# Routed expert layer, causal attention, then a second routed expert layer

A Trainium2 kernel in raw Bass, and a series of changes to it. Each change is traced through the code, then its result is given.

The kernel normalises 2,048 tokens, routes each to one of eight experts with room for 320 tokens, runs causal attention over four batches of 512 tokens, and then routes through the experts again. Gpsimd scatters normalised rows into `disp`, the sync engine loads them per expert into `XE`, and after two matmul layers gpsimd scatters the results into `ytok`, from which they are gathered into `G` and added to `X`. The tensor engine writes eight PSUM banks, `sc[0]` to `sc[3]`, `pj0`, `pj1`, `cx` and `tT`, which routing, attention and the expert layers use in turn. The vector engine does the statistics, the routing and the additions, and the scalar engine the activations and copies. Each engine runs its own program, and counted semaphores such as `idx_ready`, `scattered`, `xe_in0` and `xe_ready` order them.

## The inputs

The reference program's inputs, by name, type and shape:

~~~text
L0_attn_states: float32 [4, 512, 128]
L0_attn_Wq: float32 [128, 1024]
L0_attn_bq: float32 [1024]
L0_attn_Wk: float32 [128, 1024]
L0_attn_bk: float32 [1024]
L0_attn_Wv: float32 [128, 1024]
L0_attn_bv: float32 [1024]
L0_attn_Wo: float32 [1024, 128]
L0_attn_bo: float32 [128]
L0_ffn_gate_w: float32 [8, 128]
L0_ffn_w1: float32 [8, 128, 512]
L0_ffn_b1: float32 [8, 512]
L0_ffn_w2: float32 [8, 512, 128]
L0_ffn_b2: float32 [8, 128]
~~~

## The kernel

This version passes the check below. Parts that the changes do not touch are left out, as marked.

~~~python
from contextlib import ExitStack
import numpy as np
import concourse.bass as bass
from concourse import mybir
F32 = mybir.dt.float32
F16 = mybir.dt.float16
BF16 = mybir.dt.bfloat16
U32 = mybir.dt.uint32
ALU = mybir.AluOpType
ACT = mybir.ActivationFunctionType
X_AXIS = mybir.AxisListType.X
ABSMAX = bass.bass_isa.ReduceOp.max
P = 128
NTOK = 2048
NT = 16
GT = 4
NG = NT // GT
GN = GT * P
FIRST = ((0, 4), (4, 4), (8, 8))
NS = len(FIRST)
ROW = P + 1
E = 8
CAP = 320
SLOTS = E * CAP
DFF = 512
FT = DFF // P
NPAIR = 8
HD = 64
EPS = 1e-5
NEG = -30000.0
LN_PSHIFT = float(np.log(16.0))
ROUTE_STEPS = 13
KOFF = [0, 512, 1024, 896]
CHUNKS = [(0, 512, [0]), (512, 512, [1, 3]), (1024, 256, [2])]
ORDER = [(c, h) for c in range(3) for h in range(2)]
POOL_LOWS = [(0, 0), (0, 1), (2, 0), (2, 1)]
V_LOWS = [(1, 0), (1, 1)]
X_STATS, X_APPLY, X_TURN = {0: 2, 1: 3}, {0: 1, 1: 2, 2: 3}, {1: 1, 2: 2, 3: 3}
B1_COL, BQ_COL, BK_COL, BO_COL, GW_COL, ROWS = 0, 32, 40, 48, 49, 57
class Steps:
    def __init__(self, eng, sem, base, total):
        self.eng, self.sem, self.base, self.total, self.k = eng, sem, base, total, 0
    def done(self, ins):
        self.k += 1
        ins.then_inc(self.sem, 1)
        self.eng.wait_ge(self.sem, self.base + self.k)
    def end(self):
        assert self.k == self.total, (self.k, self.total)
def macaron(nc, x_d, wq, bq, wk, bk, wv, bv, wo, bo, gate_w, w1, b1, w2, b2, out):
    ctx = ExitStack()
    with ctx:
        def sb(name, shape, dt):
            return ctx.enter_context(nc.sbuf_tensor(name, shape, dt))
        def bank(name):
            return ctx.enter_context(nc.psum_tensor(name, [P, 512], F32))
        def sem(name):
            return ctx.enter_context(nc.semaphore(name))
        disp = [nc.dram_tensor(f"disp{k}", [SLOTS + NTOK, ROW], F32, kind="Internal").ap() for k in range(2)]
        ytok = [nc.dram_tensor(f"ytok{k}", [NTOK + SLOTS, P], F32, kind="Internal").ap() for k in range(2)]
# ... lines 60 to 62 left out
        X = sb("X", [P, NT, P], F32)
        XN = sb("XN", [P, NT, ROW], F32)
        xa = sb("xa", [P, GT, P], F32)
        G = sb("G", [P, NT, P], F32)
        xT = sb("xT", [P, NT * P], F32)
        XH = sb("XH", [P, NT * P], F16)
        XL = sb("XL", [P, NT * P], F16)
        Wf = sb("Wf", [P, 4096], F32)
        WH = sb("WH", [P, 4096], F16)
        WL = sb("WL", [P, 4096], F16)
# ... lines 73 to 76 left out
        RT = sb("RT", [P, ROWS], F32)
# ... lines 78 to 118 left out
        XE = [sb(f"XE{u}", [P, 3, ROW], F32) for u in range(2)]
# ... lines 120 to 125 left out
        Y = [sb(f"Y{u}", [P, 3, P], F32) for u in range(2)]
        am = sb("am", [P, 8], F32)
        Tq = [sb(f"Tq{u}", [P, GN], F32) for u in range(2)]
        Tk = [sb(f"Tk{u}", [P, GN], F32) for u in range(2)]
        Vh = [sb(f"Vh{u}", [P, GT, 2, HD + 1], F16) for u in range(2)]
        Vl = [sb(f"Vl{u}", [P, GT, 2, HD], F16) for u in range(2)]
        Pf = [[sb(f"Pf{h}", [P, 1280], F32) for h in range(2)], [Wf[:, 1280 * h:1280 * (h + 1)] for h in range(2)]]
        Tv = [sb("Tv", [P, GN], F32), Wf[:, 2560:2560 + GN]]
        Ph = [[sb(f"Ph{u}{h}", [P, 1280], F16) for h in range(2)] for u in range(2)]
        Pl = [[sb(f"Pl{u}{h}", [P, 1280], F16) for h in range(2)] for u in range(2)]
        bvr, bvt, bvu = Pf[0][0][:, 0:1024], Ph[0][0][:, 0:1024].bitcast(BF16), Ph[0][1][:, 0:1024].bitcast(BF16)
        rden = [sb(f"rden{h}", [P, GT], F32) for h in range(2)]
        cn = [sb(f"cn{u}", [P, GT, P], F32) for u in range(2)]
        CT = sb("CT", [P, NPAIR, GN], F32)
        yT = sb("yT", [P, GN], F32)
        sc = [bank(f"sc{i}") for i in range(4)]
        pj0, pj1, cx, tT = bank("pj0"), bank("pj1"), bank("cx"), bank("tT")
        hbank = sc
        names = """w_in rows_in b2_in bv_in slots_empty consts bvs_zero bv_zero pool_const rt_ps rt_ready
            carry0 stat_step scale_step var_ready rs_pow xn_ready xa_ready xa_ps xt_ps xt_ready
            logit_ps dl_ready el_ready mask_ready rank_ps rank_read route_step nearly idx_ready scattered
            w1_in0 w1_in1 w2_in0 w2_in1 xe_in0 xe_in1 xe_ps xe_ready h_ps h_ready y_ps y_ready y_sc0 y_sc1
            kept combined passed amax amax_all wscale bv_ready w_split w_ready
            q_ps k_ps v_ps tq tk tv v_hi v_lo
            s_ps exp_done p_hi p_lo_v p_lo_p ctx_ps rden_ready ctxn ct_ps ct_ready wo_ps yt yt_ps x_added
            x_hi x_lo out_done""".split()
        S = {n: sem(n) for n in names}
        w1_in, w2_in = [S["w1_in0"], S["w1_in1"]], [S["w2_in0"], S["w2_in1"]]
        xe_in, y_sc = [S["xe_in0"], S["xe_in1"]], [S["y_sc0"], S["y_sc1"]]
        half = lambda h: slice(HD * h, HD * h + HD)
        gsem = [sem(f"gathered{g}") for g in range(NG)]
        x_in = [sem(f"x_in{k}") for k in range(NS)]
        block = ctx.enter_context(nc.Block())
        def low_part(s, h, c):
            done, lows = ("p_lo_p", POOL_LOWS) if (c, h) in POOL_LOWS else ("p_lo_v", V_LOWS)
            return S[done], len(lows) * s + lows.index((c, h)) + 1
        def score_bank(h, c):
            return sc[2 * h + (c == 1)]
        @block.sync
        def _(sp):
            def load_w1(e, u):
                sp.dma_start(W1[u][:], w1[bass.ds(e, 1), :, :].rearrange("a d f -> (a d) f")).then_inc(w1_in[u], 16)
            def load_w2(e, u):
                sp.dma_start(W2[u][:], w2[bass.ds(e, 1), :, :].rearrange("a (t p) d -> p (a t) d", p=P)).then_inc(w2_in[u], 16)
            def load_tokens(e, u, phase):
                d = disp[phase]
                sp.dma_start(XE[u][:, 0:2, :], d[bass.ds(e * CAP, 2 * P), :].rearrange("(p j) d -> p j d", j=2)).then_inc(xe_in[u], 16)
                sp.dma_start(XE[u][0:CAP - 2 * P, 2, :], d[bass.ds(e * CAP + 2 * P, CAP - 2 * P), :]).then_inc(xe_in[u], 16)
            def fill(phase):
                sp.dma_start(disp[phase][0:SLOTS, :].rearrange("(p j) d -> p j d", p=P), empty[:]).then_inc(S["slots_empty"], 16)
                sp.dma_start(ytok[phase][0:NTOK, :].rearrange("(p j) d -> p j d", p=P), empty[:, 0:NT, 0:P]).then_inc(S["slots_empty"], 16)
            for k, (t0, tiles) in enumerate(FIRST):
                sp.dma_start(X[:, t0:t0 + tiles, :], x_v[:, t0:t0 + tiles, :]).then_inc(x_in[k], 16)
            for phase in range(2):
                if phase:
                    sp.wait_ge(S["y_ps"], E)
                else:
                    sp.wait_ge(S["consts"], 2)
                    fill(0)
                for u in range(2):
                    load_w1(u, u)
                    load_w2(u, u)
                if phase:
                    fill(1)
                sp.wait_ge(S["scattered"], 16 * NT * (phase + 1))
                load_tokens(0, 0, phase)
                load_tokens(1, 1, phase)
                n0 = E * phase
                def first_layer(e, u):
                    sp.wait_ge(S["xe_ready"], n0 + e + 1)
                    load_tokens(e + 2, u, phase)
                    sp.wait_ge(S["h_ps"], FT * (n0 + e + 1))
                    load_w1(e + 2, u)
                def second_layer(e, u):
                    sp.wait_ge(S["y_ps"], n0 + e + 1)
                    load_w2(e + 2, u)
                first_layer(0, 0)
                with sp.Fori(0, E // 2 - 2) as ee:
                    first_layer(2 * ee + 1, 1)
                    second_layer(2 * ee, 0)
                    first_layer(2 * ee + 2, 0)
                    second_layer(2 * ee + 1, 1)
                first_layer(E - 3, 1)
                second_layer(E - 4, 0)
                second_layer(E - 3, 1)
                for u in range(2):
                    sp.wait_ge(y_sc[u], 48 * (E // 2) * (phase + 1))
                for g in range(NG):
                    sp.dma_start(G[:, GT * g:GT * g + GT, :], y_v[phase][:, GT * g:GT * g + GT, :]).then_inc(gsem[g], 16)
            with sp.Fori(0, NG) as g:
                sp.wait_ge(S["combined"], NG + 1 + g)
                sp.dma_start(out_v[:, bass.ds(GT * g, GT), :], X[:, bass.ds(GT * g, GT), :]).then_inc(S["out_done"], 16)
            sp.wait_ge(S["out_done"], 16 * NG)
        @block.gpsimd
        def _(pool):
            pool.memset(mhalf[:], -0.5)
            pool.memset(identf[:], 0.0).then_inc(S["pool_const"], 1)
            pool.memset(identb[:], 0.0).then_inc(S["pool_const"], 1)
            pool.memset(onesb[:], 1.0).then_inc(S["pool_const"], 1)
            pool.memset(maskn[:], 0.0).then_inc(S["pool_const"], 1)
            pool.memset(lower[:], 1.0).then_inc(S["pool_const"], 1)
            pool.wait_ge(S["pool_const"], 5)
            for m in (identf, identb):
                pool.affine_select(out=m[:], in_=m[:], compare_op=ALU.not_equal, fill=1.0, base=0,
                                   pattern=[[-1, P]], channel_multiplier=1)
            pool.affine_select(out=maskn[:], in_=maskn[:], compare_op=ALU.is_ge, fill=NEG, base=0,
                               pattern=[[1, P]], channel_multiplier=-1)
            pool.affine_select(out=lower[:], in_=lower[:], compare_op=ALU.is_ge, fill=0.0, base=0,
                               pattern=[[1, P]], channel_multiplier=-1)
            pool.iota(pick[:], [[-1, E]], base=E, channel_multiplier=0, allow_small_or_imprecise_dtypes=True)
            pool.iota(ebase[:], [[CAP, E]], base=-1, channel_multiplier=0, allow_small_or_imprecise_dtypes=True)
            pool.iota(tok[:], [[P, NT]], base=SLOTS, channel_multiplier=1, allow_small_or_imprecise_dtypes=True)
            pool.iota(number[:], [[P, NT]], base=0, channel_multiplier=1)
            pool.memset(pshift[:], LN_PSHIFT).then_inc(S["consts"], 1)
            pool.memset(empty[:], 0.0).then_inc(S["pool_const"], 1)
            pool.wait_ge(S["pool_const"], 6)
            pool.iota(empty[:, :, P:ROW].bitcast(U32), [[1, SLOTS // P], [1, 1]], base=NTOK,
                      channel_multiplier=SLOTS // P).then_inc(S["consts"], 1)
            def inv_std(n, k0, tiles):
                a = slice(k0, k0 + tiles)
                pool.wait_ge(S["var_ready"], n + 1)
                pool.tensor_tensor(r0[:, a], ve[:, a], mhalf[:, a], ALU.pow).then_inc(S["rs_pow"], 1)
            def dispatch(n, phase, k0, tiles):
                pool.wait_ge(S["idx_ready"], n + 1)
                pool.sem_inc(S["passed"], 1)
                for t in range(k0, k0 + tiles):
                    if n == NS - 1 and t == NT - 1:
                        pool.sem_inc(S["nearly"], 1)
                    pool.indirect_dma_start(disp[phase], bass.IndirectOffsetOnAxis(ap=idx[:, t:t + 1], axis=0),
                                            XN[:, t, :], None).then_inc(S["scattered"], 16)
            def experts(phase):
                with pool.Fori(0, E // 2) as ee:
                    for u in range(2):
                        pool.wait_ge(S["y_ready"], E * phase + 2 * ee + u + 1)
                        pool.sem_inc(S["passed"], 1)
                        for j in range(3):
                            m = min(P, CAP - P * j)
                            pool.indirect_dma_start(ytok[phase], bass.IndirectOffsetOnAxis(ap=who[u][0:m, j:j + 1], axis=0),
                                                    Y[u][0:m, j, :], None).then_inc(y_sc[u], 16)
            for k, (t0, tiles) in enumerate(FIRST):
                inv_std(k, t0, tiles)
            pool.memset(bvf[:], 0.0).then_inc(S["bv_zero"], 1)
            pool.memset(bvs[:], 0.0).then_inc(S["bvs_zero"], 1)
            for u in range(2):
                pool.memset(Vh[u][:, :, :, HD:HD + 1], 1.0)
            pool.wait_ge(S["slots_empty"], 32)
            for k, (t0, tiles) in enumerate(FIRST):
                dispatch(k, 0, t0, tiles)
            pool.wait_ge(S["amax"], 1)
            pool.partition_all_reduce(am[:, 1:2], am[:, 0:1], P, ABSMAX).then_inc(S["amax_all"], 1)
            experts(0)
            def low(dst, src, hi, done):
                pool.tensor_tensor(dst, src, hi, ALU.subtract).then_inc(done, 1)
            def v_low(i, u):
                pool.wait_ge(S["v_hi"], i + 1)
                low(Vl[u][:], Tv[u][:].rearrange("p (t h d) -> p t h d", t=GT, h=2), Vh[u][:, :, :, 0:HD], S["v_lo"])
            def p_low(s, u):
                for c, h in POOL_LOWS:
                    a, n, _ = CHUNKS[c]
                    pool.wait_ge(S["p_hi"], 6 * s + 2 * c + h + 1)
                    low(Pl[u][h][:, a:a + n], Pf[u][h][:, a:a + n], Ph[u][h][:, a:a + n], S["p_lo_p"])
            def step(b, r, score=True, between=None):
                i, u = NPAIR * b + r, r % 2
                if between:
# ... lines 290 to 293 left out
            def batch_inv_std(b):
                inv_std(NS + NG + b, 0, GT)
            def batch_dispatch(b):
                dispatch(NS + b, 1, 0, GT)
            inv_std(NS, 0, GT)
            inv_std(NS + 1, 0, GT)
            for r in range(NPAIR):
                step(0, r, score=r > 0)
                if r in X_STATS:
                    inv_std(NS + X_STATS[r], 0, GT)
            pool.wait_ge(S["slots_empty"], 64)
            for r in range(NPAIR):
                step(1, r)
                if r == 4:
                    batch_inv_std(0)
            for b in range(2, NG):
                for r in range(NPAIR):
                    step(b, r, between=(lambda: batch_dispatch(b - 2)) if r == 3 else None)
                    if r == 4:
                        batch_inv_std(b - 1)
            step(NG, 0)
            batch_dispatch(NG - 2)
            batch_inv_std(NG - 1)
            batch_dispatch(NG - 1)
            pool.sem_inc(S["nearly"], 1)
            experts(1)
        @block.scalar
        def _(act):
            act.sem_inc(S["yt"], 1)
            act.sem_inc(S["ct_ready"], 1)
            act.dma_start(rows[B1_COL:B1_COL + 32, :], b1.rearrange("e (t p) -> (e t) p", p=P)).then_inc(S["rows_in"], 16)
            act.dma_start(rows[BQ_COL:BQ_COL + 8, :], bq.rearrange("(r p) -> r p", p=P)).then_inc(S["rows_in"], 16)
            act.dma_start(rows[BK_COL:BK_COL + 8, :], bk.rearrange("(r p) -> r p", p=P)).then_inc(S["rows_in"], 16)
            act.dma_start(rows[BO_COL:BO_COL + 1, :], bo.rearrange("(r p) -> r p", p=P)).then_inc(S["rows_in"], 16)
            act.dma_start(rows[GW_COL:GW_COL + 8, :], gate_w).then_inc(S["rows_in"], 16)
            act.dma_start(b2bc[:], b2.rearrange("e d -> (e d)").partition_broadcast(P)).then_inc(S["b2_in"], 16)
            act.wait_ge(S["rt_ps"], 1)
            act.activation(RT[:], pj0[:, 0:ROWS], ACT.Copy).then_inc(S["rt_ready"], 1)
            for k, w in enumerate((wq, wk, wv)):
                act.dma_start(Wf[:, 1024 * k:1024 * (k + 1)], w).then_inc(S["w_in"], 16)
            act.dma_start(Wf[:, 3072:4096].rearrange("p (r d) -> p r d", d=P), wo.rearrange("(r p) d -> p r d", p=P)).then_inc(S["w_in"], 16)
            def experts(phase):
                with act.Fori(0, E // 2) as ee:
                    for u in range(2):
                        for ft in range(FT):
                            k = FT * (2 * ee + u) + ft
                            act.wait_ge(S["h_ps"], FT * E * phase + k + 1)
                            act.activation(hT[u][:, ft, :], hbank[ft][:, 0:CAP], ACT.Relu,
                                           bias=RT[:, bass.ds(B1_COL + k, 1)]).then_inc(S["h_ready"], 1)
            def copy_xt(n, g, ps):
                act.wait_ge(S["xt_ps"], n + 1)
                act.activation(xT[:, GN * g:GN * g + GN], ps[:], ACT.Copy).then_inc(S["xt_ready"], 1)
            def exp_logits(n, k0, tiles):
                act.wait_ge(S["dl_ready"], n + 1)
                act.activation(el[:, k0:k0 + tiles], dl[:, k0:k0 + tiles], ACT.Exp).then_inc(S["el_ready"], 1)
            def split_x(g):
                act.wait_ge(S["xa_ps"], g + 1)
                act.activation(XH[:, GN * g:GN * g + GN], tT[:], ACT.Copy).then_inc(S["x_hi"], 1)
# ... lines 352 to 365 left out
            def tanh_qk(i, r):
                u = r % 2
                act.wait_ge(S["q_ps"], i + 1)
                if not (isinstance(i, int) and i < 2):
                    act.wait_ge(S["s_ps"], 6 * (i - 1))
                act.activation(Tq[u][:], pj0[:], ACT.Tanh, bias=RT[:, BQ_COL + r:BQ_COL + r + 1], scale=unscale).then_inc(S["tq"], 1)
                act.wait_ge(S["k_ps"], i + 1)
                act.activation(Tk[u][:], pj1[:], ACT.Tanh, bias=RT[:, BK_COL + r:BK_COL + r + 1], scale=unscale).then_inc(S["tk"], 1)
            def tanh_v(i, u):
                act.wait_ge(S["v_ps"], i + 1)
                if not (isinstance(i, int) and i < 2):
                    act.wait_ge(S["v_lo"], i - 1)
                act.activation(Tv[u][:], pj0[:], ACT.Tanh, scale=unscale).then_inc(S["tv"], 1)
# ... lines 379 to 384 left out
            def exps(s, u, c):
                a, n, _ = CHUNKS[c]
                for h in range(2):
                    act.wait_ge(S["s_ps"], 6 * s + 2 * c + h + 1)
                    if not (isinstance(s, int) and s < 2):
                        act.wait_ge(*low_part(s - 2, h, c))
                    act.activation(Pf[u][h][:, a:a + n], score_bank(h, c)[:, 0:n], ACT.Exp, scale=0.125,
                                   bias=pshift[:]).then_inc(S["exp_done"], 1)
            def copy_ct(t, r):
                act.wait_ge(S["ct_ps"], t + 1)
                act.activation(CT[:, r, :], tT[:], ACT.Copy).then_inc(S["ct_ready"], 1)
            def out_tanh(b, ps):
                act.wait_ge(S["wo_ps"], b + 1)
                act.activation(yT[:], ps[:], ACT.Tanh, bias=RT[:, BO_COL:BO_COL + 1]).then_inc(S["yt"], 1)
            def step(b, r, project=True, score=True, turn=True, between=None):
                i, u = NPAIR * b + r, r % 2
                if project:
# ... lines 402 to 414 left out
                    v_high(i - 1, 1 - u)
            for r in range(NPAIR):
                step(0, r, score=r > 0, turn=r > 2, between=(lambda: split_x(X_TURN[r])) if r in X_TURN else None)
            for b in range(1, NG):
                between = {3: lambda: out_tanh(b - 1, tT), 6: lambda: copy_xt(NG - 1 + b, 0, tT),
                           7: lambda: exp_logits(NS - 1 + b, 0, GT)}
                for r in range(NPAIR):
                    step(b, r, between=between.get(r))
            step(NG, 0, project=False)
            copy_ct(NPAIR * NG - 2, NPAIR - 2)
            copy_ct(NPAIR * NG - 1, NPAIR - 1)
            out_tanh(NG - 1, pj1)
            copy_xt(2 * NG - 1, 0, tT)
            exp_logits(NS - 1 + NG, 0, GT)
            experts(1)
        @block.tensor
        def _(pe):
            mm = nc.tensor.matmul
            def keep_busy(count):
                for _ in range(count):
                    mm(cx[:].rearrange("p (t n) -> p t n", t=GT), onesb[:], lower[:].unsqueeze(1).broadcast_to([P, GT, P]),
                       start=True, stop=True)
            def transpose_group(src, ps, done):
                for t in range(GT):
                    last = nc.tensor.transpose(ps[:, P * t:P * t + P], src[:, t, 0:P], identf[:])
                last.then_inc(done, 1)
            def logits(g, at, ps, done):
                for t in range(GT):
                    o = E * (GT * at + t)
                    last = mm(ps[:, o:o + E], xT[:, P * (GT * g + t):P * (GT * g + t) + P], RT[:, GW_COL:GW_COL + E],
                              start=True, stop=True)
                if done:
                    last.then_inc(S["logit_ps"], 1)
            def rank_tokens(n, k0, tiles, ps):
                pe.wait_ge(S["mask_ready"], n + 1)
                mm(ps[:, 0:tiles * E], lower[:], mask[:, k0:k0 + tiles, :].rearrange("p t e -> p (t e)"), start=True, stop=False)
                for t in range(tiles - 1):
                    mm(ps[:, E * (t + 1):tiles * E].rearrange("p (t e) -> p t e", e=E), onesb[:],
                       mask[:, k0 + t:k0 + t + 1, :].broadcast_to([P, tiles - 1 - t, E]), start=False, stop=t == tiles - 2)
                for t in range(tiles):
                    last = mm(ps[:, tiles * E:(tiles + 1) * E], onesb[:], mask[:, k0 + t, :], start=t == 0, stop=t == tiles - 1)
                last.then_inc(S["rank_ps"], 1)
            def experts(phase):
                def tokens(n, u, cnt):
                    pe.wait_ge(xe_in[u], 32 * (cnt + 1))
                    nc.tensor.transpose(tT[:, 0:P], XE[u][:, 0, 0:P], identf[:])
                    nc.tensor.transpose(tT[:, P:2 * P], XE[u][:, 1, 0:P], identf[:])
                    m = CAP - 2 * P
                    nc.tensor.transpose(tT[:, 2 * P:CAP], XE[u][0:m, 2, 0:P], identf[0:m, 0:m]).then_inc(S["xe_ps"], 1)
                def hidden(n, u, cnt, first=False):
                    pe.wait_ge(w1_in[u], 16 * (cnt + 1))
                    pe.wait_ge(S["xe_ready"], n + 1)
                    for ft in range(FT):
                        if not first:
                            pe.wait_ge(S["h_ready"], FT * (n - 1) + ft + 1)
                        mm(hbank[ft][:, 0:CAP], W1[u][:, P * ft:P * ft + P], xeT[:], start=True, stop=True).then_inc(S["h_ps"], 1)
                def outputs(n, u, cnt):
                    pe.wait_ge(w2_in[u], 16 * (cnt + 1))
                    ybank = (pj0, pj1)[u]
                    for j, m in enumerate((P, P, CAP - 2 * P)):
                        for ft in range(FT):
                            if j == 0:
                                pe.wait_ge(S["h_ready"], FT * n + ft + 1)
                            last = mm(ybank[0:m, P * j:P * j + P], hT[u][:, ft, P * j:P * j + m], W2[u][:, ft, :],
                                      start=ft == 0, stop=ft == FT - 1)
                    last.then_inc(S["y_ps"], 1)
                n0, c0 = E * phase, E // 2 * phase
                tokens(n0, 0, c0)
                hidden(n0, 0, c0, first=True)
                tokens(n0 + 1, 1, c0)
                with pe.Fori(0, E // 2 - 1) as ee:
                    for u in range(2):
                        n = n0 + 2 * ee + u
                        hidden(n + 1, 1 - u, c0 + ee + u)
                        tokens(n + 2, u, c0 + ee + 1)
                        outputs(n, u, c0 + ee)
                hidden(n0 + E - 1, 1, c0 + E // 2 - 1)
                outputs(n0 + E - 2, 0, c0 + E // 2 - 1)
                pe.wait_ge(S["y_ready"], n0 + E - 2)
                outputs(n0 + E - 1, 1, c0 + E // 2 - 1)
# ... lines 495 to 497 left out
            pe.wait_ge(S["rt_ready"], 1)
            lbank, rbank = (pj0, cx, sc[2]), (pj1, sc[3], tT)
            def turn_first(g):
                pe.wait_ge(S["xn_ready"], g + 1)
                if g >= 2:
                    pe.wait_ge(S["xt_ready"], g - 1)
                transpose_group(XN[:, GT * g:GT * g + GT], sc[g % 2], S["xt_ps"])
            def first_logits(g, k):
                t0, tiles = FIRST[k]
                pe.wait_ge(S["xt_ready"], g + 1)
                logits(g, g - t0 // GT, lbank[k], GT * (g + 1) == t0 + tiles)
            turn_first(0)
            first_logits(0, 0)
            turn_first(1)
            first_logits(1, 1)
            rank_tokens(0, *FIRST[0], rbank[0])
            turn_first(2)
            turn_first(3)
            first_logits(2, 2)
            rank_tokens(1, *FIRST[1], rbank[1])
            first_logits(3, 2)
            rank_tokens(2, *FIRST[2], rbank[2])
            pe.wait_ge(S["nearly"], 1)
            keep_busy(15)
            experts(0)
            def norm_x(g):
                pe.wait_ge(S["xa_ready"], g + 1)
                if g:
                    pe.wait_ge(S["x_lo"], g)
                transpose_group(xa, tT, S["xa_ps"])
            pe.wait_ge(S["var_ready"], NS + 1)
            keep_busy(7)
            norm_x(0)
            def wpart(w, lowpart, r):
                return (WL if lowpart else WH)[:, 1024 * w + P * r:1024 * w + P * r + P]
            TERMS = ((0, 0), (1, 0), (0, 1))
            def qk(i, b, r):
                first = isinstance(i, int) and i == 0
                if r == 0:
                    pe.wait_ge(S["x_lo"], b + 1)
                if not first:
                    pe.wait_ge(S["tv"], i)
                for w, ps, done in ((0, pj0, "q_ps"), (1, pj1, "k_ps")):
                    if w and not first:
                        pe.wait_ge(S["tk"], i)
                    if w and r == 0 and not first:
                        pe.wait_ge(S["rank_read"], NS + b - 1)
                    for t, (wl, xl) in enumerate(TERMS):
                        last = mm(ps[:], wpart(w, wl, r), (XL if xl else XH)[:, bass.ds(GN * b, GN)],
                                  start=t == 0, stop=t == 2)
                    last.then_inc(S[done], 1)
            def v(i, b, r):
                pe.wait_ge(S["tq"], i + 1)
                for t in range(GT):
                    o = pj0[:, P * t:P * t + P]
                    for k, (wl, xl) in enumerate(TERMS):
                        mm(o, (XL if xl else XH)[:, bass.ds(GN * b + P * t, P)], wpart(2, wl, r), start=k == 0, stop=False)
                    last = mm(o, onesb[:], bvs[:, P * r:P * r + P], start=False, stop=True)
                last.then_inc(S["v_ps"], 1)
            def scores(s, u, c, bank_read=None):
                first = isinstance(s, int) and s == 0
                if c == 0:
                    pe.wait_ge(S["tq"], s + 1)
# ... lines 561 to 568 left out
                for kt in kts:
                    o, w = KOFF[kt] - a, GN - P * kt
                    for h in range(2):
                        mm(score_bank(h, c)[:, o:o + w], Tk[u][half(h), P * kt:P * kt + P], Tq[u][half(h), P * kt:GN],
                           start=kt == kts[0], stop=False)
                for h in range(2):
                    for kt in kts:
                        o = KOFF[kt] - a
                        last = mm(score_bank(h, c)[:, o:o + P], identb[:], maskn[:], start=False, stop=kt == kts[-1])
                    last.then_inc(S["s_ps"], 1)
            def context(c, u, h):
# ... lines 580 to 594 left out
            def tt_free(t):
                pe.wait_ge(S["ct_ready"], t + 1)
            def context_t(t, u):
                pe.wait_ge(S["ctxn"], 2 * t + 2)
                tt_free(t)
                transpose_group(cn[u], tT, S["ct_ps"])
            def project_out(b, ps, first=0, end=NPAIR):
                tt_free(NPAIR * b + end)
                for r in range(first, end):
                    last = mm(ps[:], Wf[:, 3072 + P * r:3072 + P * r + P], CT[:, r, :], start=r == 0, stop=r == NPAIR - 1)
                if end == NPAIR:
                    last.then_inc(S["wo_ps"], 1)
            def turn_out(b):
                pe.wait_ge(S["yt"], b + 2)
                for t in range(GT):
                    last = nc.tensor.transpose(tT[:, P * t:P * t + P], yT[:, P * t:P * t + P], identf[:])
                last.then_inc(S["yt_ps"], 1)
            def turn_batch(b):
                pe.wait_ge(S["xn_ready"], NG + b + 1)
                transpose_group(XN, tT, S["xt_ps"])
            def route_logits(b, ps):
                pe.wait_ge(S["xt_ready"], NG + b + 1)
                logits(0, 0, ps, True)
            def rank_batch(b, ps):
                rank_tokens(NS + b, 0, GT, ps)
            def step(b, r, project=True, score=True, mix=True, turn=True, early=None, late=None, end=None,
                     c1_read=None, tt_read=None):
                i, u = NPAIR * b + r, r % 2
# ... lines 623 to 651 left out
            for r in range(NPAIR):
                turned = r in X_TURN
                step(0, r, score=r > 0, mix=r > 1, turn=r > 2, early=(lambda: norm_x(X_TURN[r])) if turned else None,
                     tt_read=(S["x_lo"], NG) if r == 3 else None)
            for b in range(1, NG):
                early = {3: lambda: project_out(b - 1, tT), 4: lambda: turn_out(b - 1), 6: lambda: turn_batch(b - 1)}
                tt_read = {3: (S["yt"], b + 1),
                           4: (S["x_added"], b),
                           6: (S["xt_ready"], NG + b)}
                late = {7: lambda: rank_batch(b - 1, pj1)}
                end = {6: lambda: route_logits(b - 1, sc[1])}
                c1_read = {7: (S["dl_ready"], NS + b)}
                for r in range(NPAIR):
                    step(b, r, early=early.get(r), late=late.get(r), end=end.get(r),
                         c1_read=c1_read.get(r), tt_read=tt_read.get(r))
            step(NG, 0, project=False)
            pairs = NPAIR * NG
            pe.wait_ge(S["rank_read"], NS + NG - 1)
            project_out(NG - 1, pj1, 0, 6)
            context_t(pairs - 2, 0)
            context(pairs - 1, 1, 0)
            context(pairs - 1, 1, 1)
            project_out(NG - 1, pj1, 6, 7)
            context_t(pairs - 1, 1)
            project_out(NG - 1, pj1, 7, 8)
            turn_out(NG - 1)
            keep_busy(20)
            pe.wait_ge(S["x_added"], NG)
            turn_batch(NG - 1)
            route_logits(NG - 1, sc[1])
            rank_batch(NG - 1, sc[3])
            pe.wait_ge(S["nearly"], 2)
            keep_busy(16)
            experts(1)
        @block.vector
        def _(dve):
            cnt = {"ln": 0}
            def ln_stats(n, first_tile, k0, tiles):
                s = Steps(dve, S["stat_step"], 2 * n, 2)
                dve.memset(spare[:], 0.0)
                for t in range(tiles):
                    last = dve.bn_stats(st[:, k0 + t, :], X[:, bass.ds(first_tile + t, 1), :].rearrange("p a d -> p (a d)"))
                s.done(last)
                dve.memset(spare[:], 0.0)
                for t in range(k0, k0 + tiles):
                    last = dve.bn_aggr(mv[:, t, :], st[:, t, :])
                s.done(last)
                a = slice(k0, k0 + tiles)
                dve.tensor_scalar(ve[:, a], mv[:, a, 1], EPS, None, ALU.add).then_inc(S["var_ready"], 1)
                s.end()
            def ln_scale(n, k0, tiles):
# ... lines 703 to 715 left out
            def choose(s, n, k0, tiles, ps):
                a = slice(k0, k0 + tiles)
                lg = ps[:, 0:tiles * E].rearrange("p (t e) -> p t e", e=E)
                wide = lambda v: v[:, a].unsqueeze(2).broadcast_to([P, tiles, E])
                dve.wait_ge(S["logit_ps"], n + 1)
                s.done(dve.tensor_reduce(mx[:, a], lg, X_AXIS, ALU.max))
                dve.tensor_tensor(dl[:, a], lg, wide(mx), ALU.subtract).then_inc(S["dl_ready"], 1)
                dve.wait_ge(S["dl_ready"], n + 1)
                s.done(dve.tensor_scalar(m0[:, a], dl[:, a], 0.0, None, ALU.is_equal))
                s.done(dve.tensor_tensor(ms[:, a], m0[:, a], pick[:].unsqueeze(1).broadcast_to([P, tiles, E]), ALU.mult))
                s.done(dve.tensor_reduce(m2[:, a], ms[:, a], X_AXIS, ALU.max))
                dve.tensor_tensor(mask[:, a], ms[:, a], wide(m2), ALU.is_equal).then_inc(S["mask_ready"], 1)
            def place(s, n, first_tile, k0, tiles, ps):
                a = slice(k0, k0 + tiles)
                every = lambda v: v[:].unsqueeze(1).broadcast_to([P, tiles, E])
                tiles_at = bass.ds(first_tile, tiles)
                dve.wait_ge(S["mask_ready"], n + 1)
                dve.tensor_tensor(bases[:, a], every(ebase), mask[:, a], ALU.mult)
                dve.wait_ge(S["rank_ps"], n + 1)
                s.done(dve.tensor_tensor(pos[:, a], ps[:, 0:tiles * E].rearrange("p (t e) -> p t e", e=E), every(carry), ALU.add))
                dve.tensor_reduce(base[:, a], bases[:, a], X_AXIS, ALU.add)
                dve.tensor_tensor(carry[:], carry[:], ps[:, tiles * E:(tiles + 1) * E], ALU.add).then_inc(S["rank_read"], 1)
                s.done(dve.tensor_tensor(ranks[:, a], pos[:, a], mask[:, a], ALU.mult))
                s.done(dve.tensor_reduce(rank[:, a], ranks[:, a], X_AXIS, ALU.add))
# ... lines 740 to 742 left out
                s.done(dve.tensor_tensor(sk[:, a], sd[:, a], keep[:, a], ALU.mult))
                dve.tensor_tensor(idx[:, a], sk[:, a], tok[:, tiles_at], ALU.add).then_inc(S["idx_ready"], 1)
                dve.wait_ge(S["el_ready"], n + 1)
                s.done(dve.tensor_reduce(se[:, a], el[:, a], X_AXIS, ALU.add))
                s.done(dve.reciprocal(pr[:, a], se[:, a]))
                s.done(dve.scalar_tensor_tensor(wts[:, tiles_at], pr[:, a], 0.5, keep[:, a], ALU.mult, ALU.mult))
                s.end()
            def experts(phase):
                m = CAP - 2 * P
                def tokens(n, u, cnt):
                    dve.wait_ge(xe_in[u], 32 * (cnt + 1))
                    dve.tensor_copy(nxt[u][:, 0:2], XE[u][:, 0:2, P:ROW].rearrange("p j a -> p (j a)").bitcast(U32))
                    dve.tensor_copy(nxt[u][0:m, 2:3], XE[u][0:m, 2, P:ROW].bitcast(U32))
                    dve.wait_ge(S["xe_ps"], n + 1)
                    dve.tensor_copy(xeT[:], tT[:, 0:CAP]).then_inc(S["xe_ready"], 1)
                def keep_numbers(n, u, cnt):
                    dve.wait_ge(S["xe_ready"], n + 1)
                    if not (isinstance(cnt, int) and cnt == 0):
                        dve.wait_ge(y_sc[u], 48 * cnt)
                    dve.tensor_copy(who[u][:, 0:2], nxt[u][:, 0:2])
                    dve.tensor_copy(who[u][0:m, 2:3], nxt[u][0:m, 2:3]).then_inc(S["kept"], 1)
                def outputs(n, e, u):
                    yb = (pj0, pj1)[u]
                    dve.wait_ge(S["y_ps"], n + 1)
                    bias = b2bc[:, bass.ds(P * e, P)]
                    dve.tensor_tensor(Y[u][:, 0:2, :], yb[:, 0:2 * P].rearrange("p (j d) -> p j d", j=2),
                                      bias.unsqueeze(1).broadcast_to([P, 2, P]), ALU.add)
                    dve.tensor_tensor(Y[u][0:m, 2, :], yb[0:m, 2 * P:3 * P], b2bc[0:m, bass.ds(P * e, P)],
                                      ALU.add).then_inc(S["y_ready"], 1)
                def split_weights(e):
                    part = bass.ds(512 * e, 512)
                    dve.tensor_scalar(WH[:, part], Wf[:, part], am[:, 4:5], None, ALU.mult).then_inc(S["w_ready"], 1)
                    dve.wait_ge(S["w_ready"], e + 1)
                    dve.scalar_tensor_tensor(WL[:, part], Wf[:, part], am[:, 4:5], WH[:, part], ALU.mult,
                                             ALU.subtract).then_inc(S["w_split"], 1)
                n0, c0 = E * phase, E // 2 * phase
                tokens(n0, 0, c0)
                tokens(n0 + 1, 1, c0)
                def pair(ee, last):
                    for u in range(2):
                        e = 2 * ee + u
                        keep_numbers(n0 + e, u, c0 + ee)
                        if not last:
                            dve.wait_ge(S["kept"], n0 + e + 1)
                            tokens(n0 + e + 2, u, c0 + ee + 1)
                        if phase == 0:
                            split_weights(e)
                        outputs(n0 + e, e, u)
                pair(0, False)
                with dve.Fori(1, E // 2 - 1) as ee:
                    pair(ee, False)
                pair(E // 2 - 1, True)
            def combine(phase, g):
                dve.wait_ge(gsem[g], 16 * (phase + 1))
                for t in range(GT * g, GT * g + GT):
                    last = dve.scalar_tensor_tensor(X[:, t, :], G[:, t, :], wts[:, t:t + 1], X[:, t, :], ALU.mult, ALU.add)
                last.then_inc(S["combined"], 1)
            dve.memset(carry[:], 0.0).then_inc(S["carry0"], 1)
            def first_stats(k):
                dve.wait_ge(x_in[k], 16)
                ln_stats(k, FIRST[k][0], *FIRST[k])
            def first_apply(k):
                t0, tiles = FIRST[k]
                ln_scale(k, t0, tiles)
                for t in range(t0, t0 + tiles, GT):
                    ln_apply(XN[:, t:t + GT], t, t, GT, S["xn_ready"])
            steps = [Steps(dve, S["route_step"], ROUTE_STEPS * k, ROUTE_STEPS) for k in range(NS)]
            def first_choose(k):
                choose(steps[k], k, *FIRST[k], (pj0, cx, sc[2])[k])
            def first_place(k):
                place(steps[k], k, FIRST[k][0], *FIRST[k], (pj1, sc[3], tT)[k])
# ... lines 814 to 856 left out
            def x_stats(g):
                combine(0, g)
                dve.wait_ge(S["combined"], g + 1)
                ln_stats(NS + g, GT * g, 0, GT)
# ... lines 861 to 865 left out
            def x_low(g):
                dve.wait_ge(S["x_hi"], g + 1)
                dve.tensor_tensor(XL[:, GN * g:GN * g + GN], tT[:], XH[:, GN * g:GN * g + GN], ALU.subtract).then_inc(S["x_lo"], 1)
# ... lines 869 to 885 left out
            def normalise(c, u, h):
# ... lines 887 to 892 left out
                dve.tensor_tensor(cn[u][:, :, HD * h:HD * h + HD], heads[:, :, 0:HD],
                                  rden[h][:].unsqueeze(2).broadcast_to([P, GT, HD]), ALU.mult).then_inc(S["ctxn"], 1)
            def step(b, r, score=True, mix=True, turn=True, between=None, late=None):
                i, u = NPAIR * b + r, r % 2
                if turn:
# ... lines 898 to 916 left out
            def norm_batch(n, g):
                ln_scale(NS + NG - 1 + n, 0, GT)
                dve.wait_ge(S["scattered"], 16 * (NT + GT * g))
                dve.tensor_copy(XN[:, 0:GT, P:ROW].rearrange("p t a -> p (t a)").bitcast(U32), number[:, bass.ds(GT * g, GT)])
                ln_apply(XN, GT * g, 0, GT, S["xn_ready"])
# ... lines 922 to 931 left out
            def batch_stats(b):
                ln_stats(NS + NG + b, GT * b, 0, GT)
            def batch_place(b, s, ps):
                place(s, NS + b, GT * b, 0, GT, ps)
# ... lines 936 to 957 left out
_INS = ["L0_attn_states", "L0_attn_Wq", "L0_attn_bq", "L0_attn_Wk", "L0_attn_bk", "L0_attn_Wv", "L0_attn_bv",
        "L0_attn_Wo", "L0_attn_bo", "L0_ffn_gate_w", "L0_ffn_w1", "L0_ffn_b1", "L0_ffn_w2", "L0_ffn_b2"]
def kernel(**inputs):
# ... lines 961 to 964 left out
    for name in _INS:
        a = np.ascontiguousarray(inputs[name])
        arrays[f"in_{name}"] = a
        args.append(nc.dram_tensor(f"in_{name}", a.shape, mybir.dt.from_np(a.dtype), kind="ExternalInput").ap())
    args.append(nc.dram_tensor("out", (4, 512, 128), F32, kind="ExternalOutput").ap())
# ... lines 970 to 973 left out
~~~

## The check

Each version is built for the chip and then run in the instruction-level simulator with its race detector on. The run must end, and the outputs must be finite and agree with the reference within bounds. A version can fail by a data race (a PSUM bank conflict among them), a semaphore race, a deadlock, NaN or inf, wrong values, a read of memory that it has not written, or a refusal by the build. The simulator fills memory that was never written with NaN and refuses most reads of bytes that still belong to an earlier tile.

## Change 1, to the kernel above

~~~diff
--- before.py
+++ after.py
@@ -517,8 +517,8 @@
             rank_tokens(1, *FIRST[1], rbank[1])
             first_logits(3, 2)
             rank_tokens(2, *FIRST[2], rbank[2])
-            pe.wait_ge(S["nearly"], 1)
-            keep_busy(15)
+            pe.wait_ge(S["scattered"], 16 * (NT - 3))
+            keep_busy(17)
             experts(0)
             def norm_x(g):
                 pe.wait_ge(S["xa_ready"], g + 1)
~~~

The tensor engine's wait before `experts(0)` moves from `nearly` to `scattered` at `16 * (NT - 3)`, and `keep_busy` there runs 17 times instead of 15. Two things are to be checked: whether `scattered` has a well-defined meaning at that value while later scatters may be in flight, and whether the wait orders the vector engine's reads of `cx` before `keep_busy` overwrites it.

In phase 0 `dispatch` covers the `FIRST` parts of 4, 4 and 8 tiles, so gpsimd issues 16 scatters, each with `.then_inc(S["scattered"], 16)`. The only wait in `dispatch` is `pool.wait_ge(S["idx_ready"], n + 1)`, which follows the indices and not the landing of an earlier scatter, so all 16 may be in flight. The new wait asks for 16 × 13 = 208 of 256 counts. The Trainium skill's page "DMA: Bandwidth & Descriptors" says that 16 engines each post one count as they finish, and that a count shared by transfers in flight does not tell which has landed. The first thirteen scatters meet 208, and so do the last thirteen. The wait is a semaphore race.

`cx` is `lbank[1]`, and `choose` reads it twice before its `mask_ready` increment. `rank_tokens(1, *FIRST[1], rbank[1])` has already waited for `mask_ready` at 2, so those reads are ordered. `keep_busy` reads only `onesb` and `lower`, and the sync engine loads tokens after the full 256, so a chip would lose no data; the rule against an ambiguous count is what breaks.

Verdict: it fails with a semaphore race.

Result: the version failed with a semaphore race.

~~~text
SemaphoreRace: PE (I-2142) waits for semaphore $130 scattered >= 208, which can be met by Pool (I-331) (incremented it to 16), Pool (I-334) (incremented it to 32), Pool (I-337) (incremented it to 48), Pool (I-340) (incremented it to 64), Pool (I-345) (incremented it to 80), Pool (I-348) (incremented it to 96), Pool (I-351) (incremented it to 112), Pool (I-354) (incremented it to 128), Pool (I-359) (incremented it to 144), Pool (I-362) (incremented it to 160), Pool (I-365) (incremented it to 176), Pool (I-368) (incremented it to 192), Pool (I-371) (incremented it to 208) and also by Pool (I-340) (incremented it to 64), Pool (I-345) (incremented it to 80), Pool (I-348) (incremented it to 96), Pool (I-351) (incremented it to 112), Pool (I-354) (incremented it to 128), Pool (I-359) (incremented it to 144), Pool (I-362) (incremented it to 160), Pool (I-365) (incremented it to 176), Pool (I-368) (incremented it to 192), Pool (I-371) (incremented it to 208), Pool (I-374) (incremented it to 224), Pool (I-377) (incremented it to 240), Pool (I-381) (incremented it to 256): on hardware the wait may pass after either.
~~~

## Change 2, to the kernel above

~~~diff
--- before.py
+++ after.py
@@ -143,7 +143,7 @@
         hbank = sc
         names = """w_in rows_in b2_in bv_in slots_empty consts bvs_zero bv_zero pool_const rt_ps rt_ready
             carry0 stat_step scale_step var_ready rs_pow xn_ready xa_ready xa_ps xt_ps xt_ready
-            logit_ps dl_ready el_ready mask_ready rank_ps rank_read route_step nearly idx_ready scattered
+            logit_ps dl_ready el_ready mask_ready rank_ps rank_read route_step idx_ready scattered
             w1_in0 w1_in1 w2_in0 w2_in1 xe_in0 xe_in1 xe_ps xe_ready h_ps h_ready y_ps y_ready y_sc0 y_sc1
             kept combined passed amax amax_all wscale bv_ready w_split w_ready
             q_ps k_ps v_ps tq tk tv v_hi v_lo
@@ -249,8 +249,6 @@
                 pool.wait_ge(S["idx_ready"], n + 1)
                 pool.sem_inc(S["passed"], 1)
                 for t in range(k0, k0 + tiles):
-                    if n == NS - 1 and t == NT - 1:
-                        pool.sem_inc(S["nearly"], 1)
                     pool.indirect_dma_start(disp[phase], bass.IndirectOffsetOnAxis(ap=idx[:, t:t + 1], axis=0),
                                             XN[:, t, :], None).then_inc(S["scattered"], 16)
             def experts(phase):
@@ -315,7 +313,6 @@
             batch_dispatch(NG - 2)
             batch_inv_std(NG - 1)
             batch_dispatch(NG - 1)
-            pool.sem_inc(S["nearly"], 1)
             experts(1)
         @block.scalar
         def _(act):
@@ -517,16 +514,12 @@
             rank_tokens(1, *FIRST[1], rbank[1])
             first_logits(3, 2)
             rank_tokens(2, *FIRST[2], rbank[2])
-            pe.wait_ge(S["nearly"], 1)
-            keep_busy(15)
             experts(0)
             def norm_x(g):
                 pe.wait_ge(S["xa_ready"], g + 1)
                 if g:
                     pe.wait_ge(S["x_lo"], g)
                 transpose_group(xa, tT, S["xa_ps"])
-            pe.wait_ge(S["var_ready"], NS + 1)
-            keep_busy(7)
             norm_x(0)
             def wpart(w, lowpart, r):
                 return (WL if lowpart else WH)[:, 1024 * w + P * r:1024 * w + P * r + P]
@@ -675,13 +668,10 @@
             context_t(pairs - 1, 1)
             project_out(NG - 1, pj1, 7, 8)
             turn_out(NG - 1)
-            keep_busy(20)
             pe.wait_ge(S["x_added"], NG)
             turn_batch(NG - 1)
             route_logits(NG - 1, sc[1])
             rank_batch(NG - 1, sc[3])
-            pe.wait_ge(S["nearly"], 2)
-            keep_busy(16)
             experts(1)
         @block.vector
         def _(dve):
~~~

The change removes every `keep_busy` call, the semaphore `nearly` with its increments and waits, and the tensor engine's `var_ready` wait. Two things are to be checked: whether the `xe_in` waits in `experts` order the vector engine's reads of `tT`, `sc[2]` and `sc[3]` before those banks are overwritten, and whether `xa_ready` orders `norm_x(0)` after the last expert read of `tT`.

`place` reads its rank bank in the `pos` and `carry` additions and only then, further down the vector engine's strict FIFO, increments `idx_ready`. Part 2 uses `tT` and part 1 uses `sc[3]`; `sc[2]` is read by `choose` ahead of `mask_ready`, for which `rank_tokens(2, *FIRST[2], rbank[2])` waits at 3. The last `dispatch` of phase 0 needs `idx_ready` at 3. The sync engine needs `scattered` at 16 × 16 = 256, all the scatters, before `load_tokens`, and `tokens` waits for `xe_in[0]` at 32 before it writes `tT`. `hidden` comes later still. In phase 1 the same links carry counts of 7, 512 and 160, so `sc[3]` is covered there too.

The last expert read of `tT` is the copy that raises `xe_ready` to 8. `hidden(n0 + E - 1, 1, c0 + E // 2 - 1)` waits for 8, and it precedes `norm_x(0)` on the tensor engine. The bank is therefore free before `xa_ready` is even tested, and that wait has only `xa` to guard. Both increments and both waits of `nearly` leave together.

Verdict: it passes the check.

Result: the version passed the check.

## Change 3, on top of change 2

~~~diff
--- before.py
+++ after.py
@@ -143,7 +143,7 @@
         hbank = sc
         names = """w_in rows_in b2_in bv_in slots_empty consts bvs_zero bv_zero pool_const rt_ps rt_ready
             carry0 stat_step scale_step var_ready rs_pow xn_ready xa_ready xa_ps xt_ps xt_ready
-            logit_ps dl_ready el_ready mask_ready rank_ps rank_read route_step idx_ready scattered
+            logit_ps dl_ready el_ready mask_ready rank_ps rank_read route_step nearly idx_ready scattered
             w1_in0 w1_in1 w2_in0 w2_in1 xe_in0 xe_in1 xe_ps xe_ready h_ps h_ready y_ps y_ready y_sc0 y_sc1
             kept combined passed amax amax_all wscale bv_ready w_split w_ready
             q_ps k_ps v_ps tq tk tv v_hi v_lo
@@ -259,7 +259,7 @@
                         for j in range(3):
                             m = min(P, CAP - P * j)
                             pool.indirect_dma_start(ytok[phase], bass.IndirectOffsetOnAxis(ap=who[u][0:m, j:j + 1], axis=0),
-                                                    Y[u][0:m, j, :], None).then_inc(y_sc[u], 16)
+                                                    Y[u][0:m, j, :], None, bounds_check=NTOK - 1, oob_is_err=False).then_inc(y_sc[u], 16)
             for k, (t0, tiles) in enumerate(FIRST):
                 inv_std(k, t0, tiles)
             pool.memset(bvf[:], 0.0).then_inc(S["bv_zero"], 1)
@@ -427,10 +427,6 @@
         @block.tensor
         def _(pe):
             mm = nc.tensor.matmul
-            def keep_busy(count):
-                for _ in range(count):
-                    mm(cx[:].rearrange("p (t n) -> p t n", t=GT), onesb[:], lower[:].unsqueeze(1).broadcast_to([P, GT, P]),
-                       start=True, stop=True)
             def transpose_group(src, ps, done):
                 for t in range(GT):
                     last = nc.tensor.transpose(ps[:, P * t:P * t + P], src[:, t, 0:P], identf[:])
~~~

The change declares `nearly` again, deletes the function `keep_busy`, and gives the scatter into `ytok` a bounds check at `NTOK - 1` that skips larger indices without error. Two things are to be checked: whether each scatter still adds its full 16 to `y_sc` when rows are skipped, and whether every `ytok` row that is later gathered into `G` lies within the bound.

The scatter keeps `.then_inc(y_sc[u], 16)` and is issued from gpsimd. The Trainium skill's page "DMA: Bandwidth & Descriptors" says that on this path all 16 engines post their count whatever the transfer's shape, so skipped rows take nothing from it. Three scatters give 48 per expert, and four experts per `u` give 192 per phase. The sync engine's `48 * (E // 2) * (phase + 1)` asks for 192 and 384, and the vector engine's `48 * cnt` keeps step.

`number` holds p + 128t, which is 0 to 2047, one value per token. `empty` carries `base=NTOK` with 20 slots per partition, so an unfilled slot holds 2048 + 20p + j, from 2048 to 4607. A bound of 2047 passes every token and skips only unfilled slots. `G` has 128 × 16 = 2,048 places, one per token, and `combine` adds each to its token's row of `X`. A token without a slot still finds the zeros that `fill` put in `ytok[phase][0:NTOK, :]`.

The calls of `keep_busy` and the uses of `nearly` were already deleted in the version it starts from.

Verdict: it passes the check.

Result: the version passed the check.

## Change 4, to the kernel above

~~~diff
--- before.py
+++ after.py
@@ -525,8 +525,6 @@
                 if g:
                     pe.wait_ge(S["x_lo"], g)
                 transpose_group(xa, tT, S["xa_ps"])
-            pe.wait_ge(S["var_ready"], NS + 1)
-            keep_busy(7)
             norm_x(0)
             def wpart(w, lowpart, r):
                 return (WL if lowpart else WH)[:, 1024 * w + P * r:1024 * w + P * r + P]
@@ -675,7 +673,6 @@
             context_t(pairs - 1, 1)
             project_out(NG - 1, pj1, 7, 8)
             turn_out(NG - 1)
-            keep_busy(20)
             pe.wait_ge(S["x_added"], NG)
             turn_batch(NG - 1)
             route_logits(NG - 1, sc[1])
~~~

The change removes the tensor engine's `var_ready` wait with `keep_busy(7)` before `norm_x(0)`, and `keep_busy(20)` after `turn_out(NG - 1)`. Two things are to be checked: whether `xa_ready` alone orders the transposes of `norm_x(0)` after the vector engine's last expert read of `tT`, and whether the remaining `keep_busy(16)` writes `cx` only after `normalise` has finished reading it.

The vector engine's `tokens` reads `tT` in `dve.tensor_copy(xeT[:], tT[:, 0:CAP]).then_inc(S["xe_ready"], 1)`, eight times in phase 0. On the tensor engine `hidden(n0 + E - 1, 1, c0 + E // 2 - 1)` stands before `norm_x(0)` and waits for `xe_ready` at n + 1 = 8. All eight reads are thus complete before `xa_ready` is tested. That wait has only `xa` to guard, and the order on `tT` never rested on `var_ready`.

`normalise` ends in the multiply of `heads` by `rden`, which increments `ctxn` once per pair and head: 32 × 2 = 64. `context_t(pairs - 1, 1)` waits for 2 × 31 + 2 = 64, and it precedes `keep_busy(16)` in the same program, so `cx` has been read when it is overwritten. The deleted `keep_busy(20)` only wrote `cx`; `pe.wait_ge(S["x_added"], NG)` still separates `turn_out(NG - 1)` from `turn_batch(NG - 1)` on `tT`.

The wait for `nearly` at 2 is met by one increment in `dispatch`, at `n == NS - 1 and t == NT - 1`, and one after `batch_dispatch(NG - 1)`.

Verdict: it passes the check.

Result: the version passed the check.

## Change 5, on top of change 3

~~~diff
--- before.py
+++ after.py
@@ -143,7 +143,7 @@
         hbank = sc
         names = """w_in rows_in b2_in bv_in slots_empty consts bvs_zero bv_zero pool_const rt_ps rt_ready
             carry0 stat_step scale_step var_ready rs_pow xn_ready xa_ready xa_ps xt_ps xt_ready
-            logit_ps dl_ready el_ready mask_ready rank_ps rank_read route_step nearly idx_ready scattered
+            logit_ps dl_ready el_ready mask_ready rank_ps rank_read route_step idx_ready scattered
             w1_in0 w1_in1 w2_in0 w2_in1 xe_in0 xe_in1 xe_ps xe_ready h_ps h_ready y_ps y_ready y_sc0 y_sc1
             kept combined passed amax amax_all wscale bv_ready w_split w_ready
             q_ps k_ps v_ps tq tk tv v_hi v_lo
@@ -259,7 +259,7 @@
                         for j in range(3):
                             m = min(P, CAP - P * j)
                             pool.indirect_dma_start(ytok[phase], bass.IndirectOffsetOnAxis(ap=who[u][0:m, j:j + 1], axis=0),
-                                                    Y[u][0:m, j, :], None, bounds_check=NTOK - 1, oob_is_err=False).then_inc(y_sc[u], 16)
+                                                    Y[u][0:m, j, :], None).then_inc(y_sc[u], 16)
             for k, (t0, tiles) in enumerate(FIRST):
                 inv_std(k, t0, tiles)
             pool.memset(bvf[:], 0.0).then_inc(S["bv_zero"], 1)
~~~

The change drops `nearly` from the semaphore names and takes the bounds check off the scatter into `ytok`, so every index in `who` is written. Two things are to be checked: whether every index in `who`, those of empty slots included, names a row inside `ytok` that no other slot uses, and whether no engine's code still refers to `nearly`.

`ytok` has NTOK + SLOTS = 2048 + 2560 = 4,608 rows. `fill` writes `empty` into `disp` so that slot s = 20p + j carries the number 2048 + s, from 2048 to 4607, each once and each inside `ytok`. `number` gives the tokens p + 128t, from 0 to 2047, and a phase scatters each token once. A slot therefore holds either its own empty number or that of the one token written there, so two slots never share a number. `load_tokens` takes 256 + 64 = 320 rows from `e * CAP`, and the scatters use 128, 128 and 64 of them, so every index in one scatter is distinct. `fill` finishes first: gpsimd waits for `slots_empty` at 32 and 64 before the dispatches of the two phases. Rows above 2047 merely absorb empty slots, while `G` has 2,048 places, one per token.

`nearly` had two increments on gpsimd and two waits on the tensor engine. All four were deleted before the version it starts from, where only the declaration stood; dropping the name removes a semaphore that had no part in any order.

Verdict: it passes the check.

Result: the version passed the check.

## Change 6, to the kernel above

~~~diff
--- before.py
+++ after.py
@@ -680,8 +680,6 @@
             turn_batch(NG - 1)
             route_logits(NG - 1, sc[1])
             rank_batch(NG - 1, sc[3])
-            pe.wait_ge(S["nearly"], 2)
-            keep_busy(16)
             experts(1)
         @block.vector
         def _(dve):
~~~

The change removes the tensor engine's wait for `nearly` at 2 and `keep_busy(16)` before `experts(1)`. Two things are to be checked: whether the `xe_in` waits in `experts(1)` order the vector engine's reads of `sc[1]` and `sc[3]` before `hidden` overwrites them, and whether the scalar engine's `copy_xt` has read `tT` before `tokens` writes it.

`sc[1]` takes the last batch's logits, which `choose` reads for n = 6 before it raises `mask_ready` to 7. `rank_batch(NG - 1, sc[3])` waits for that 7, so `sc[1]` is free before `experts(1)` begins. `place` reads `sc[3]` in the `pos` and `carry` additions and, later in the vector engine's strict FIFO, raises `idx_ready` to 7. `batch_dispatch(NG - 1)` waits for 7 and then issues its four scatters. The sync engine needs `scattered` at 16 × 16 × 2 = 512, which is every scatter of both phases, before it loads tokens. Phase 0 left `xe_in[0]` at 4 × 32 = 128, and `tokens` in phase 1 waits for 32 × 5 = 160, which only the new load supplies. `hidden` follows that wait.

The scalar engine's `copy_xt(2 * NG - 1, 0, tT)` raises `xt_ready` to 8 on finishing its read. `route_logits(NG - 1, sc[1])` waits for NG + 3 + 1 = 8, ahead of `tokens` in the tensor engine's program, so `tT` is free. Gpsimd's second increment of `nearly` stays and blocks nothing.

Verdict: it passes the check.

Result: the version passed the check.

## Change 7, on top of change 6

~~~diff
--- before.py
+++ after.py
@@ -315,7 +315,6 @@
             batch_dispatch(NG - 2)
             batch_inv_std(NG - 1)
             batch_dispatch(NG - 1)
-            pool.sem_inc(S["nearly"], 1)
             experts(1)
         @block.scalar
         def _(act):
@@ -517,16 +516,12 @@
             rank_tokens(1, *FIRST[1], rbank[1])
             first_logits(3, 2)
             rank_tokens(2, *FIRST[2], rbank[2])
-            pe.wait_ge(S["nearly"], 1)
-            keep_busy(15)
             experts(0)
             def norm_x(g):
                 pe.wait_ge(S["xa_ready"], g + 1)
                 if g:
                     pe.wait_ge(S["x_lo"], g)
                 transpose_group(xa, tT, S["xa_ps"])
-            pe.wait_ge(S["var_ready"], NS + 1)
-            keep_busy(7)
             norm_x(0)
             def wpart(w, lowpart, r):
                 return (WL if lowpart else WH)[:, 1024 * w + P * r:1024 * w + P * r + P]
~~~

The change removes gpsimd's second increment of `nearly`, the tensor engine's waits for `nearly` and for `var_ready` at `NS + 1`, and the two `keep_busy` calls after them. Two things are to be checked: whether `experts(0)` overwrites `tT`, `sc[2]` and `sc[3]` only after routing has read them, and whether no remaining wait needs a count of `nearly` that is never reached.

`experts(0)` first writes `tT` in `tokens`, after `pe.wait_ge(xe_in[u], 32 * (cnt + 1))` at 32. The sync engine raises that count only after `scattered` reaches 256, all 16 scatters, and the last `dispatch` of phase 0 needs `idx_ready` at 3. Each `place` reads its rank bank, `sc[3]` for part 1 and `tT` for part 2, and then increments `idx_ready` further down the vector engine's strict FIFO. `sc[2]` is read in `choose` before `mask_ready` reaches 3, for which `rank_tokens(2, *FIRST[2], rbank[2])` waits. `hidden` writes the `sc` banks after all of this, so routing has finished with all three.

`nearly` keeps one increment, in `dispatch` at `n == NS - 1 and t == NT - 1`. The wait at 2 was deleted in the version it starts from and the wait at 1 goes here, so the final count of 1 holds nothing up.

The lost `var_ready` wait stood before `norm_x(0)`. There `hidden` for expert 7 has already waited for `xe_ready` at 8, the last expert read of `tT`, and `xa_ready` still guards `xa`.

Verdict: it passes the check.

Result: the version passed the check.
